# A change to a kernel

A Trainium2 kernel in raw Bass. Each change is traced through the code before it is run; then its result is given, and at the end why.

## The inputs

From the reference program:

~~~python
kernel_name = 'mk_cond_seq_d4_seqx_r8_6e42ae'
~~~

The reference program's inputs, by name, type and shape:

~~~text
x: float32 [32, 32, 256]
itok_B_1_2: int32 [32]
itok_B_17_1546: int32 [32]
_lenS: int32 [32]
L0_cond_W_down: float32 [3, 256, 128]
L0_cond_b_down: float32 [3, 128]
L0_cond_W_up: float32 [3, 128, 256]
L0_cond_b_up: float32 [3, 256]
L0_cond_gamma: float32 [3, 256]
L0_cond_beta: float32 [3, 256]
L1_cond_Wq: float32 [256, 256]
L1_cond_Wk: float32 [256, 256]
L1_cond_Wv: float32 [256, 256]
L1_cond_Wp: float32 [256, 256]
L1_cond_bp: float32 [256]
L1_cond_cW1: float32 [256, 1024]
L1_cond_cb1: float32 [1024]
L1_cond_cW2: float32 [1024, 256]
L1_cond_cb2: float32 [256]
L1_cond_mW1: float32 [512, 1024]
L1_cond_mb1: float32 [1024]
L1_cond_mW2: float32 [1024, 256]
L1_cond_mb2: float32 [256]
L2_cond_W_down: float32 [3, 256, 128]
L2_cond_b_down: float32 [3, 128]
L2_cond_W_up: float32 [3, 128, 256]
L2_cond_b_up: float32 [3, 256]
L2_cond_gamma: float32 [3, 256]
L2_cond_beta: float32 [3, 256]
L3_cond_W_down: float32 [3, 256, 128]
L3_cond_b_down: float32 [3, 128]
L3_cond_W_up: float32 [3, 128, 256]
L3_cond_b_up: float32 [3, 256]
L3_cond_ln_w: float32 [3, 256]
L3_cond_ln_b: float32 [3, 256]
~~~

## The kernel

This version passes the check below. Parts that the changes do not touch are left out, as marked.

~~~python
from contextlib import ExitStack
import concourse.bass as bass
from concourse import mybir
F32 = mybir.dt.float32
F32R = mybir.dt.float32r
I32 = mybir.dt.int32
U32 = mybir.dt.uint32
ALU = mybir.AluOpType
ACT = mybir.ActivationFunctionType
X_AXIS = mybir.AxisListType.X
P = 128
B, S, D = 32, 32, 256
N = B * S
R = 3
KD = D // P
HID = 4 * D
JT = HID // P
HALF = N // 2
G = HALF // P
WB = P // S
WIN = N // P
MESSY = (4, 5)
FULL = WIN - len(MESSY)
PASSES = FULL + 2 * len(MESSY)
ORDER = {0: (0, 1, 2, 3, 6, 7, 4, 5), 2: tuple(range(WIN)), 3: tuple(range(WIN))}
HALF_FULL = 4
LN_EPS = 1e-5
SCALE = float(D) ** -0.5
BD, GAMMA0, BETA0, GAMMA2, BETA2 = (0, 1, 2), 3, 5, 7, 9
PER_ROLE = 11
BP = PER_ROLE * R
CB1, CB2 = BP + KD, BP + KD + JT
MB1, MB2 = CB2 + KD, CB2 + KD + JT
ROWS = MB2 + KD
XSLOTS, YSLOTS, WSLOTS, TSLOTS = 3, 4, 4, 8
LOAD_BANKS = (2, 2, 1, 2, 1, 2, 1, 2)
PROJECT_BANKS, SCORE_BANKS = (0, 4), (2, 7)
PHASES = ((0, HALF), (HALF, HALF), (0, HALF), (HALF, HALF // 2), (HALF + HALF // 2, HALF // 2))
STAGE = 3
def full_column(c):
    return c if c < MESSY[0] else c - len(MESSY)
def row_column(c):
    return FULL + c - MESSY[0] if c in MESSY else full_column(c)
def role_columns(c):
    if c in MESSY:
        return [FULL + 2 * (c - MESSY[0]) + n for n in range(2)]
    return [full_column(c)]
def place_of(layer, c):
    return ORDER[layer].index(c)
def like_done(layer, c):
    return 1 + sum((d in MESSY) == (c in MESSY) for d in ORDER[layer][:place_of(layer, c)])
def passes_of(layer):
    return [(c, column) for c in ORDER[layer] for column in role_columns(c)]
def pass_of(layer, c):
    return [n for n, (d, _) in enumerate(passes_of(layer)) if d == c]
def plan():
    steps = [("order",), ("chunk_vecs",), ("fold_transpose", 0), ("fold_transpose", 1), ("vectors",), ("fold", 0, 0), ("load", 0, 0),
             ("fold", 0, 1), ("fold_low", 0)]
    first = (("up0", 1), ("center0", 2), ("down0", 0), ("load0", -1), ("turn0", 3))
    last_a = (("down2", 0), ("down3", 2), ("center2", 1), ("finish3", 4))
    last_b = (("load2", -1), ("up2", 0), ("turn2", 1), ("up3", 2))
    def tick0(t):
        for name, late in first:
            if 0 <= t - late < WIN:
                steps.append((name[:-1], 0, ORDER[0][t - late]))
    for t in range(7):
        tick0(t)
        if t == 0:
            steps.append(("rest",))
        if t == 2:
            steps.append(("seq_vecs",))
        if t in (2, 4):
            steps.append(("fold", 1, t // 4))
        if t == 5:
            steps.append(("fold_low", 1))
    steps.extend([("split", 0)])
    tick0(7)
    steps.extend([("project", 0)])
    tick0(8)
    steps.extend([("scores", 0)])
    tick0(9)
    steps.extend([("probs", 0), ("values", 0)])
    tick0(10)
    steps.extend([("split", 1), ("mix", 0), ("project", 1), ("weights", 0), ("values", 1), ("weights", 1),
                  ("scores", 1), ("probs", 1), ("weights", 2), ("weights", 3)])
    steps.extend([("hidden", 0, j) for j in range(4)])
    steps.extend([("codes",), ("mix", 1)])
    steps.extend([("hidden", 0, j) for j in range(4, 8)])
    steps.extend([("weights", 4), ("outer", 0, 0), ("weights", 5)])
    for j in range(JT):
        steps.append(("hidden", 1, j))
        if j in (1, 4):
            steps.append(("weights", 6 + (j == 4)))
    steps.extend([("outer", 1, 0), ("weights", 8)])
    for j in range(JT):
        steps.append(("hidden", 2, j))
        if j == 3:
            steps.append(("weights", 9))
    steps.extend([("outer", 2, 0)])
    starts = {0: 0, 1: 1, 2: 2, 3: 3, 4: 6, 5: 7, 6: 11, 7: 12}
    def half_tick(n):
        for name, late in (last_a, last_b)[n % 2]:
            for c, start in starts.items():
                if start == n // 2 - late:
                    steps.append((name[:-1], int(name[-1]), c))
    n = -1
    for phase in (3, 4):
        for unit in [("hidden", phase, j) for j in range(JT)] + [("outer", phase, q) for q in range(4)]:
            steps.append(unit)
            if unit != ("hidden", 3, 0):
                half_tick(n)
                n += 1
    while n < 2 * (starts[WIN - 1] + 5):
        half_tick(n)
        n += 1
    return steps
def build(nc, a, out):
    steps = plan()
    with ExitStack() as ctx:
        at = [(nc.sbuf_base + 31) // 32 * 32]
        def place(name, shape, dt, offset=None):
            size = 4
            for n in shape[1:]:
                size *= n
            size = (size + 31) // 32 * 32
            if offset is None:
                offset = at[0]
                at[0] += size
            return nc.alloc_sbuf_tensor_at(name, shape, dt, offset=offset)
        def sem(name):
            return ctx.enter_context(nc.semaphore(name))
        bank = [ctx.enter_context(nc.psum_tensor(f"bank{b}", [P, 512], F32)) for b in range(8)]
        scratch = at[0]
        roles_i = place("roles_i", [P, B], I32)
        roles = place("roles", [P, B], F32)
        lower = place("lower", [B, B], F32)
        same = place("same", [B, B], F32)
        is_role = place("is_role", [P, R, B], F32)
        more = place("more", [P, R + 1, 8], F32)
        seat = place("seat", [B, P], F32)
        seat2 = place("seat2", [B, P], F32)
        spread = place("spread", [B, 2, P], F32)
        sorts = place("sorts", [B, B], F32)
        at[0] = max(at[0], scratch + 4 * KD * HALF)
        ident = place("ident", [P, P], F32)
        count_row = place("count_row", [P, B], F32)
        four_row = place("four_row", [P, 8], F32)
        tok_col = place("tok_col", [P, 1], F32)
        part_col = place("part_col", [P, 1], F32)
        gelu_first = place("gelu_first", [P, 1], F32)
        part_col2 = place("part_col2", [P, 1], F32)
        row_col = place("row_col", [P, 1], F32)
        seq_col = place("seq_col", [P, 1], F32)
        seq_from = place("seq_from", [P, WB - 1], F32)
        past = place("past", [P, WB - 1], F32)
        power = place("power", [P, 1], F32)
        role_col_i = place("role_col_i", [B, 2], I32)
        role_col = place("role_col", [B, 1], F32)
        role_of = place("role_of", [B, R], F32)
        counts = place("counts", [P, R + 1], F32)
        fours = place("fours", [P, R + 1], F32)
        bounds = place("bounds", [P, R + 1], F32)
        in_four = place("in_four", [B, 1], F32)
        picks = place("picks", [B, 2, R], F32)
        range_of = place("range_of", [B, 2], F32)
        window_of = place("window_of", [B, FULL], F32)
        is_full = place("is_full", [B, 1], F32)
        rows_of = place("rows_of", [B, FULL], F32)
        over = place("over", [P, FULL], F32)
        chunk_role = place("chunk_role", [P, PASSES], F32)
        chunk_role_i = place("chunk_role_i", [P, PASSES], I32)
        taken = place("taken", [B, R], F32)
        left = place("left", [B, R], F32)
        big = place("big", [B, R], F32)
        left_big = place("left_big", [B, R], F32)
# ... lines 176 to 186 left out
        rest_values = place("rest_values", [B, 4], F32)
        from_row_i = place("from_row_i", [P, WIN], U32)
        rest_role = place("rest_role", [P, 2 * WB], F32)
        token_role_i = place("token_role_i", [P, 2], U32)
# ... lines 191 to 232 left out
        hot_rest = place("hot_rest", [P, 2 * WB], F32)
        hot = place("hot", [P, WIN, P], F32R)
        x1T = place("x1T", [P, KD, N], F32)
        cw1_at = at[0]
# ... lines 237 to 307 left out
        rest_ready = sem("rest_ready")
        role_hot_ready = sem("role_hot_ready")
        chunk_vecs_ps = sem("chunk_vecs_ps")
        seq_hot_ready = sem("seq_hot_ready")
        seq_vecs_ps = sem("seq_vecs_ps")
        seq_vecs_ready = sem("seq_vecs_ready")
        code_sorts_ready = sem("code_sorts_ready")
        codes_ps = sem("codes_ps")
        codes_ready = sem("codes_ready")
        normB_ready = sem("normB_ready")
        dots_copied = sem("dots_copied")
        xT_ps = sem("xT_ps")
        xA_ready = sem("xA_ready")
        downA_ps = sem("downA_ps")
        hA_ready = sem("hA_ready")
        hB_ready = sem("hB_ready")
        hA_raw = sem("hA_raw")
        hB_raw = sem("hB_raw")
        hA_kept = sem("hA_kept")
        hB_kept = sem("hB_kept")
        bu_late_ready = sem("bu_late_ready")
        upA_ps = sem("upA_ps")
        varA_ready = sem("varA_ready")
        rstdA_ready = sem("rstdA_ready")
        normA_ready = sem("normA_ready")
        normA_T_ps = sem("normA_T_ps")
        x1_window = sem("x1_window")
        x1_rest = sem("x1_rest")
        zB_ready = sem("zB_ready")
        zB_rest = sem("zB_rest")
        downB_ps = sem("downB_ps")
        upB_ps = sem("upB_ps")
        varB_ready = sem("varB_ready")
        rstdB_ready = sem("rstdB_ready")
        out_ready = sem("out_ready")
        values_ps = sem("values_ps")
        values_ready = sem("values_ready")
        x1_split = sem("x1_split")
        project_ps = sem("project_ps")
        y_ready = sem("y_ready")
        scores_ps = sem("scores_ps")
        dots_ready = sem("dots_ready")
        exp_ready = sem("exp_ready")
        probs_ready = sem("probs_ready")
        mix_ps = sem("mix_ps")
        ao_high = sem("ao_high")
        ao_ready = sem("ao_ready")
        hidden_ps = sem("hidden_ps")
        g_high = sem("g_high")
        g_ready = sem("g_ready")
        outer_ps = sem("outer_ps")
        cms_full_ready = sem("cms_full_ready")
        cms_high = sem("cms_high")
        cms_ready = sem("cms_ready")
        sum_ready = sem("sum_ready")
        x2_ready = sem("x2_ready")
        def lane_a(layer, c):
            return place_of(layer, c) + (WIN if layer else 0)
        def pass_a(layer, c):
            return [n + (PASSES if layer else 0) for n in pass_of(layer, c)]
        def like_a(layer, c):
            return like_done(layer, c) + ((len(MESSY) if c in MESSY else FULL) if layer else 0)
        def chain_bank(layer, c):
            if layer == 0:
                return 4 + place_of(0, c) % 3
            if layer == 2:
                return 4 + c % 2
            return 6 + c % 2 if c < 6 else 2 + c % 2
        def turn_bank(layer, c):
            return 7 if layer == 0 else chain_bank(2, c)
        def ring_bank(phase, j):
            return 2 + j % (3 if phase < 3 else 2)
        def x1_done(c):
            return (x1_rest, like_done(0, c)) if c in MESSY else (x1_window, KD * like_done(0, c))
        def zB_done(c):
            return (zB_rest, like_done(2, c)) if c in MESSY else (zB_ready, like_done(2, c))
        def first_final(c):
            return 1 + sum((c + 1) * P > tok for tok, _ in PHASES[3:])
        def half_of(phase):
            lo, width = PHASES[phase]
            return lo // HALF, slice(lo % HALF, lo % HALF + width)
        def rows(w, t):
            return a[w][t * P:(t + 1) * P, :]
        def four_tiles(w, t):
            return a[w][t * 4 * P:(t + 1) * 4 * P, :].rearrange("(k p) n -> p k n", p=P)
        def wide(slot):
            return stage[slot][:, :]
        def tiled(slot):
            return stage[slot][:, :].rearrange("p (k n) -> p k n", n=D)
        pieces = []
        for t in range(KD):
            pieces.append((rows("L1_cond_cW1", t), wide, [w[:, t, :] for w in cw1]))
        for t in range(2):
            pieces.append((four_tiles("L1_cond_cW2", t), tiled, [w[:, 4 * t:4 * t + 4, :] for w in cw2]))
        for t in range(2 * KD):
            pieces.append((rows("L1_cond_mW1", t), wide, [w[:, t, :] for w in mw1]))
        for t in range(2):
            pieces.append((four_tiles("L1_cond_mW2", t), tiled, [w[:, 4 * t:4 * t + 4, :] for w in mw2]))
        def filling(p):
            return (p + 2) % STAGE, (p + 2) // STAGE + 1
        down_w = {0: "L0_cond_W_down", 2: "L2_cond_W_down", 3: "L3_cond_W_down"}
        up_w = {0: "L0_cond_W_up", 2: "L2_cond_W_up", 3: "L3_cond_W_up"}
        block = ctx.enter_context(nc.Block())
        @block.sync
        def _(sp):
            sp.dma_start(roles_i[:, :], a["itok_B_1_2"].partition_broadcast(P)).then_inc(ids_in, 16)
            sp.dma_start(role_col_i[:, 0:1], a["itok_B_1_2"].rearrange("(b o) -> b o", o=1)).then_inc(ids_in, 16)
            sp.dma_start(role_col_i[:, 1:2], a["itok_B_17_1546"].rearrange("(b o) -> b o", o=1)).then_inc(ids_in, 16)
            for n, pair in enumerate((("L1_cond_Wq", "L1_cond_Wk"), ("L1_cond_Wv", "L1_cond_Wp"))):
                for m, w in enumerate(pair):
                    sp.dma_start(tiled(n)[:, KD * m:KD * (m + 1), :],
                                 a[w].rearrange("(k p) n -> p k n", p=P)).then_inc(stage_in[n], 16)
            def piece(p):
                slot, _ = filling(p)
                src, view, _ = pieces[p]
                if p == 1:
                    sp.wait_ge(wT_ps, 2)
                elif p == 2:
                    sp.wait_ge(fold_ps, KD)
                elif p > 2:
                    sp.wait_ge(w_ready, p - STAGE + 1)
                sp.dma_start(view(slot), src).then_inc(stage_in[slot], 16)
            role = {}
            def load_role(column):
                role[column] = sp.value_load(chunk_role_i[0:1, column:column + 1], min_val=0, max_val=R - 1)
            def adapter_weights(layer, n):
                c, column = passes_of(layer)[n]
                if layer == 3:
                    slot, down, up, done = n % WSLOTS, wdB, wuB, wB_in
                    if n >= WSLOTS:
                        sp.wait_ge(upB_ps, place_of(3, passes_of(3)[n - WSLOTS][0]) + 1)
                else:
                    i = n + (PASSES if layer else 0)
                    slot, down, up, done = i % WSLOTS, wdA, wuA, wA_in
                    if i >= WSLOTS:
                        user, m = (0, i - WSLOTS) if i - WSLOTS < PASSES else (2, i - WSLOTS - PASSES)
                        sp.wait_ge(upA_ps, lane_a(user, passes_of(user)[m][0]) + 1)
                r = role[column]
                sp.dma_start(down[slot][:, :, :],
                             a[down_w[layer]].rearrange("r (k p) n -> r p k n", p=P)[bass.ds(r, 1), :, :, :]
                             .rearrange("r p k n -> (r p) k n")).then_inc(done[slot], 16)
                sp.dma_start(up[slot][:, :],
                             a[up_w[layer]][bass.ds(r, 1), :, :].rearrange("r p n -> (r p) n")).then_inc(done[slot], 16)
            sp.wait_ge(constants, 2)
            for m, w in enumerate(("L0_cond_b_up", "L2_cond_b_up", "L3_cond_b_up")):
                sp.dma_start(bu_rows[0:2 * R, m, :],
                             a[w].unsqueeze(0).to_broadcast([2, R, D])).then_inc(bu_late_in if m else bu_in, 16)
            piece(0)
            sp.wait_ge(chunks_ready, 1)
            for n in range(PASSES):
                if n == FULL:
                    sp.wait_ge(rest_roles_ready, 1)
                load_role(passes_of(0)[n][1])
                adapter_weights(0, n)
                if n == 7:
                    piece(1)
            for name, w in (("gamma3", "L3_cond_ln_w"), ("beta3", "L3_cond_ln_b")):
                sp.dma_start(table[name][:, :, :], a[w].partition_broadcast(P)).then_inc(tables_in, 16)
            piece(2)
            piece(3)
            for n in range(WSLOTS):
                adapter_weights(2, n)
                adapter_weights(3, n)
            for p in range(4, len(pieces)):
                piece(p)
            for n in range(WSLOTS, PASSES):
                adapter_weights(2, n)
                adapter_weights(3, n)
        @block.tensor
        def _(pe):
            read = [None] * 8
            def take(b, done, value):
                if read[b]:
                    pe.wait_ge(*read[b])
                read[b] = (done, value)
            def split_matmul(dst, w, x, first, last):
                pe.matmul(dst, w[0], x[0], start=first, stop=False)
                pe.matmul(dst, w[0], x[1], start=False, stop=False)
                return pe.matmul(dst, w[1], x[0], start=False, stop=last)
            def vectors():
                pe.wait_ge(constants, 2)
                pe.wait_ge(vectors_in, (3 + 4 * KD) * 16)
                pe.wait_ge(mlp_vectors_in, 5 * 16)
                take(0, vectors_ready, 1)
                pe.transpose(bank[0][:, 0:ROWS], vec_rows[:, :], ident[0:ROWS, 0:ROWS]).then_inc(vectors_ps, 1)
            def find_order():
                pe.wait_ge(sorts_ready, 1)
                take(1, rows_in_ready, 1)
                pe.matmul(bank[1][:, 0:FULL], seat[:, :], rows_of[:, :], start=True, stop=True).then_inc(order_ps, 1)
            def rest():
                pe.wait_ge(rest_sorts_ready, 1)
                pe.wait_ge(spread_ready, 1)
                take(0, rest_ready, 1)
                pe.matmul(bank[0][:, 0:4], seat2[:, :], rest_values[:, :], start=True, stop=True)
                pe.matmul(bank[0][:, 8:8 + 2 * WB], spread[:, 0, :], sorts[:, 16:24],
                          start=True, stop=True).then_inc(rest_ps, 1)
            def chunk_vectors():
                pe.wait_ge(role_hot_ready, 1)
                pe.wait_ge(vectors_in, (3 + 4 * KD) * 16)
                take(5, chunk_vecs_ready, 1)
                pe.matmul(bank[5][:, 0:PER_ROLE * FULL], vec_rows[0:PER_ROLE * R, :],
                          role_pick[:, :, :].rearrange("p v c -> p (v c)"), start=True, stop=True).then_inc(chunk_vecs_ps, 1)
            def seq_vectors():
                pe.wait_ge(seq_hot_ready, 1)
                take(0, seq_vecs_ready, 1)
                pe.matmul(bank[0][:, 0:PER_ROLE * 2 * WB], vec_rows[0:PER_ROLE * R, :],
                          seq_pick[:, :, :].rearrange("p v c -> p (v c)"), start=True, stop=True).then_inc(seq_vecs_ps, 1)
            def codes_sorted():
                pe.wait_ge(code_sorts_ready, 1)
                take(6, codes_ready, 1)
                pe.matmul(bank[6][:, 0:B], spread[:, 1, :], sorts[:, :], start=True, stop=True).then_inc(codes_ps, 1)
            def fold_transpose(part):
                pe.wait_ge(constants, 2)
                for n, (slot, half) in ((0, (0, 0)), (1, (0, 1))) if part == 0 else ((2, (1, 0)),):
                    pe.wait_ge(stage_in[slot], 32)
                    take(2 + n, wT_ready, n + 1)
                    for i in range(KD):
                        for t in range(KD):
                            tr = pe.transpose(bank[2 + n][:, t * D + i * P:t * D + (i + 1) * P],
                                              tiled(slot)[:, KD * half + i, t * P:(t + 1) * P], ident[:, :])
                    tr.then_inc(wT_ps, 1)
            def fold(n, m):
                left, right = (("q", "k"), ("v", None))[n]
                if m == 0:
                    take(2 * n + 1, fold_ready, n + 1)
                    pe.wait_ge(wT_ready, 2 + n)
                for t in range(KD):
                    moving = wT[right][:, t, :] if right else tiled(1)[:, KD + t, :]
                    mm = pe.matmul(bank[2 * n + 1][:, m * D:(m + 1) * D], wT[left][:, t, m * P:(m + 1) * P],
                                   moving, start=(t == 0), stop=(t == KD - 1))
                if m == KD - 1:
                    mm.then_inc(fold_ps, 1)
            def load(layer, c):
                if layer:
                    return
                b = LOAD_BANKS[place_of(0, c)]
                n = place_of(0, c)
                take(b, xA_ready, n + 1)
                pe.wait_ge(x_in[n], 16)
                for m in range(KD):
                    tr = pe.transpose(bank[b][:, m * P:(m + 1) * P], x_tok[n][:, m * P:(m + 1) * P], ident[:, :])
                tr.then_inc(xT_ps, 1)
            def down(layer, c):
                b = chain_bank(layer, c)
                if layer == 0:
                    take(b, normA_ready, place_of(0, c) + 1)
                if layer == 3:
                    take(b, normB_ready, c + 1)
                    pe.wait_ge(*zB_done(c))
                    x, wd, w_in, turns, done = zB[c % XSLOTS], wdB, wB_in, pass_of(3, c), downB_ps
                else:
                    i = lane_a(layer, c)
                    if layer == 2:
                        take(b, *zB_done(c))
                    pe.wait_ge(xA_ready, i + 1)
                    x, wd, w_in, turns, done = xA[i % XSLOTS], wdA, wA_in, pass_a(layer, c), downA_ps
                if c == 0:
                    pe.wait_ge(bu_late_ready if layer else bu_ready, 1)
                pe.wait_ge(hot_ready, 1 if c < MESSY[0] else 2)
                for m in range(KD):
                    pe.matmul(bank[b][:, m * P:(m + 1) * P], x[:, m, :], ident[:, :], start=(m == 0), stop=False,
                              is_transpose=True, skip_group_check=True)
                pe.matmul(bank[b][:, 0:D], hot[:, c, :], bu[:, (0, 2, 3).index(layer), :], start=False, stop=True,
                          skip_group_check=True)
                for part, n in enumerate(turns):
                    pe.wait_ge(w_in[n % WSLOTS], 32 * (n // WSLOTS + 1))
                    for k in range(KD):
                        mm = pe.matmul(bank[b][:, D + part * P:D + (part + 1) * P], wd[n % WSLOTS][:, k, :], x[:, k, :],
                                       start=False, stop=(k == KD - 1), skip_group_check=True)
                mm.then_inc(done, 1)
            def up(layer, c):
                dst = bank[chain_bank(layer, c)][:, 0:D]
                if layer == 3:
                    pe.wait_ge(hB_kept if c in MESSY else hB_ready, like_done(3, c))
                    h, wu, turns, done = hB[c % XSLOTS], wuB, pass_of(3, c), upB_ps
                else:
                    i = lane_a(layer, c)
                    pe.wait_ge(hA_kept if c in MESSY else hA_ready, like_a(layer, c))
                    h, wu, turns, done = hA[i % XSLOTS], wuA, pass_a(layer, c), upA_ps
                for part, n in enumerate(turns):
                    mm = pe.matmul(dst, h[:, part, :], wu[n % WSLOTS][:, :], start=False, stop=(n == turns[-1]),
                                   skip_group_check=True)
                mm.then_inc(done, 1)
            def turn(layer, c):
                b, i = turn_bank(layer, c), lane_a(layer, c)
                if layer == 0:
                    take(b, *x1_done(c))
                pe.wait_ge(normA_ready, i + 1)
                for m in range(KD):
                    tr = pe.transpose(bank[b][:, m * P:(m + 1) * P], yA[i % YSLOTS][:, m * P:(m + 1) * P], ident[:, :])
                tr.then_inc(normA_T_ps, 1)
            def values(h):
                pe.wait_ge(fold_ready, 2)
                pe.wait_ge(x1_split, h + 1)
                for q in range(2):
                    take(2 + q, values_ready, 2 * h + q + 1)
                    for n in (2 * q, 2 * q + 1):
                        for k in range(KD):
                            mm = split_matmul(bank[2 + q][:, n % 2 * D:(n % 2 + 1) * D],
                                              [v[:, k, n * P:(n + 1) * P] for v in x1], [v[:, k, :] for v in wvp],
                                              k == 0, k == KD - 1)
                    mm.then_inc(values_ps, 1)
            def pair(base, w, x, done, read_by, h):
                for m in range(KD):
                    take(base + m, read_by, KD * h + m + 1)
                    for k in range(KD):
                        mm = split_matmul(bank[base + m][:, :], [v[:, k, m * P:(m + 1) * P] for v in w],
                                          [v[:, k, :] for v in x], k == 0, k == KD - 1)
                    mm.then_inc(done, 1)
            def project(h):
                pe.wait_ge(fold_ready, 1)
                pe.wait_ge(x1_split, h + 1)
                pair(PROJECT_BANKS[h], wqk, x1, project_ps, y_ready, h)
            def scores(h):
                pe.wait_ge(y_ready, KD * (h + 1))
                take(SCORE_BANKS[h], dots_copied, h + 1)
                for n in range(G):
                    for k in range(KD):
                        mm = pe.matmul(bank[SCORE_BANKS[h]][:, n * P:(n + 1) * P], y_T[:, k, n * P:(n + 1) * P],
                                       x1T[:, k, h * HALF + n * P:h * HALF + (n + 1) * P],
                                       start=(k == 0), stop=(k == KD - 1))
                mm.then_inc(scores_ps, 1)
            def mix(h):
                pe.wait_ge(values_ready, 2 * (h + 1))
                pe.wait_ge(probs_ready, h + 1)
                for m in range(KD):
                    take(m, ao_ready, KD * h + m + 1)
                    for n in range(G):
                        mm = pe.matmul(bank[m][:, n * P:(n + 1) * P], values_tok[h][:, n, m * P:(m + 1) * P],
                                       probs_T[:, n, :], start=True, stop=True)
                    mm.then_inc(mix_ps, 1)
# ... lines 639 to 681 left out
        def _(act):
# ... lines 683 to 694 left out
            def chunk_vectors():
                act.wait_ge(chunk_vecs_ps, 1)
                act.copy(chunk_vecs[:, :, :].rearrange("p v c -> p (v c)"),
                         bank[5][:, 0:PER_ROLE * FULL]).then_inc(chunk_vecs_ready, 1)
            def seq_vectors():
                act.wait_ge(seq_vecs_ps, 1)
                act.copy(seq_vecs[:, :, :].rearrange("p v c -> p (v c)"),
                         bank[0][:, 0:PER_ROLE * 2 * WB]).then_inc(seq_vecs_ready, 1)
            def vectors():
                act.wait_ge(vectors_ps, 1)
                act.copy(vecs[:, :], bank[0][:, 0:ROWS]).then_inc(vectors_ready, 1)
            def fold_transpose(part):
                for n, w in ((0, "q"), (1, "k")) if part == 0 else ((2, "v"),):
                    act.wait_ge(wT_ps, n + 1)
                    act.copy(wT[w][:, :, :].rearrange("p t n -> p (t n)"), bank[2 + n][:, :]).then_inc(wT_ready, 1)
            def fold(n, m):
                if m < KD - 1:
                    return
                act.wait_ge(fold_ps, n + 1)
                act.copy((wqk, wvp)[n][0][:, :, :].rearrange("p k n -> p (k n)"), bank[2 * n + 1][:, :]).then_inc(fold_high, 1)
            def load(layer, c):
                if layer:
                    return
                n = place_of(0, c)
                act.wait_ge(xT_ps, n + 1)
                if n >= XSLOTS:
                    act.wait_ge(downA_ps, n - XSLOTS + 1)
                act.copy(xA[n % XSLOTS][:, :, :].rearrange("p k n -> p (k n)"),
                         bank[LOAD_BANKS[n]][:, 0:D]).then_inc(xA_ready, 1)
            def down(layer, c):
# ... lines 725 to 735 left out
                kind = (0, 2, 3).index(layer)
                if c not in MESSY:
                    act.activation(dst[:, 0, :], bank[chain_bank(layer, c)][:, D:D + P], ACT.Gelu,
                                   bias=chunk_vecs[:, BD[kind], full_column(c):full_column(c) + 1]).then_inc(done, 1)
# ... lines 740 to 745 left out
            def turn0(c):
                if c in MESSY:
                    return
                act.wait_ge(normA_T_ps, place_of(0, c) + 1)
                for m in range(KD):
                    src = bank[turn_bank(0, c)][:, m * P:(m + 1) * P]
                    ins = act.activation(x1T[:, m, c * P:(c + 1) * P], src, ACT.Identity,
                                         bias=chunk_vecs[:, BETA0 + m, full_column(c):full_column(c) + 1],
                                         scale=chunk_vecs[:, GAMMA0 + m, full_column(c):full_column(c) + 1])
                    ins.then_inc(x1_window, 1)
            def turn2(c):
                if c in MESSY:
                    return
                act.wait_ge(normA_T_ps, lane_a(2, c) + 1)
                if c >= XSLOTS:
                    act.wait_ge(downB_ps, c - XSLOTS + 1)
                for m in range(KD):
                    ins = act.activation(zB[c % XSLOTS][:, m, :], bank[turn_bank(2, c)][:, m * P:(m + 1) * P],
                                         ACT.Identity,
                                         bias=chunk_vecs[:, BETA2 + m, full_column(c):full_column(c) + 1],
                                         scale=chunk_vecs[:, GAMMA2 + m, full_column(c):full_column(c) + 1])
                ins.then_inc(zB_ready, 1)
            def values(h):
                for q in range(2):
                    act.wait_ge(values_ps, 2 * h + q + 1)
                    act.copy(values_tok[h][:, 2 * q:2 * q + 2, :].rearrange("p g n -> p (g n)"),
                             bank[2 + q][:, :]).then_inc(values_ready, 1)
            def project(h):
                if h:
                    act.wait_ge(scores_ps, h)
                for m in range(KD):
                    act.wait_ge(project_ps, KD * h + m + 1)
                    act.copy(y_T[:, m, :], bank[PROJECT_BANKS[h] + m][:, :]).then_inc(y_ready, 1)
            def scores(h):
                act.wait_ge(dots_ready, h + 1)
                act.activation(weighed[:, :, :].rearrange("p g n -> p (g n)"),
                               dots[:, :, :].rearrange("p g n -> p (g n)"), ACT.Exp, scale=SCALE).then_inc(exp_ready, 1)
            def mix(h):
                for m in range(KD):
                    act.wait_ge(mix_ps, KD * h + m + 1)
                    act.activation(ao[h][0][:, m, :], bank[m][:, :], ACT.Identity,
                                   bias=vecs[:, BP + m:BP + m + 1]).then_inc(ao_high, 1)
            def hidden(phase, j):
                n, width = phase * JT + j, PHASES[phase][1]
                b = ring_bank(phase, j)
                act.wait_ge(hidden_ps, n + 1)
                bias = vecs[:, (CB1 if phase < 2 else MB1) + j:(CB1 if phase < 2 else MB1) + j + 1]
                if n >= 2:
                    act.wait_ge(g_ready, n - 1)
                act.activation(g_full[n % 2][:, 0:width], bank[b][:, 0:width], ACT.Gelu, bias=bias)
                if phase and j == 0:
                    act.wait_ge(outer_ps, KD * phase)
                act.activation(g[0][:, j, 0:width], bank[b][:, 0:width], ACT.Gelu,
                               bias=bias).then_inc(g_high, 1)
            def outer(phase, part):
                if phase < 2:
                    if phase:
                        act.wait_ge(outer_ps, 2 * KD)
                    for m in range(KD):
                        act.wait_ge(cms_full_ready, KD * phase + m + 1)
                        act.copy(cms[phase][0][:, m, :], cms_full[:, m, :]).then_inc(cms_high, 1)
# ... lines 807 to 814 left out
        def _(dve):
            own = [0]
            def link(ins):
                own[0] += 1
                ins.then_inc(dve_own, 1)
                dve.wait_ge(dve_own, own[0])
            def then(ins):
                own[0] += 1
                ins.then_inc(dve_own, 1)
                dve.wait_ge(dve_own, own[0] - 1)
# ... lines 825 to 879 left out
            def find_order():
                dve.wait_ge(order_ps, 1)
                dve.tensor_scalar(from_row_i[:, 0:FULL], bank[1][:, 0:FULL], tok_col[:, 0:1], None,
                                  ALU.add).then_inc(rows_in_ready, 1)
                link(dve.tensor_scalar(hot_col[:, :], chunk_role[:, 0:FULL], role_row_of[:, 0:1], None, ALU.is_equal))
                dve.tensor_copy(hot[:, 0:MESSY[0], :], hot_col[:, 0:MESSY[0]].unsqueeze(2)
                                .to_broadcast([P, MESSY[0], P])).then_inc(hot_ready, 1)
# ... lines 887 to 913 left out
            def rest():
                dve.wait_ge(rest_ps, 1)
                dve.tensor_scalar(from_row_i[:, FULL:WIN], bank[0][:, 0:2], tok_col[:, 0:1], None,
                                  ALU.add).then_inc(rest_rows_ready, 1)
                link(dve.tensor_scalar(rest_role[:, :], bank[0][:, 8:8 + 2 * WB], 0.0, float(R - 1), ALU.max, ALU.min))
# ... lines 919 to 932 left out
                dve.tensor_copy(hot[:, MESSY[0]:MESSY[1] + 1, :].rearrange("p w (j s) -> p (w j) s", s=S),
                                hot_rest[:, :].unsqueeze(2).to_broadcast([P, 2 * WB, S]))
                dve.tensor_copy(hot[:, MESSY[1] + 1:WIN, :], hot_col[:, MESSY[0]:FULL].unsqueeze(2)
                                .to_broadcast([P, FULL - MESSY[0], P])).then_inc(hot_ready, 1)
            def sort_codes():
                dve.tensor_scalar(full_window[:, :], window_of[:, :], is_full[:, 0:1], None, ALU.mult)
                link(dve.tensor_scalar(full_seat[:, :], count_row[0:B, 0:WB], in_four[:, 0:1], None, ALU.is_equal))
                for lo, first, n in ((0, 0, 4), (24, 4, 2)):
                    ins = dve.tensor_tensor(sorts[:, lo:lo + WB * n].rearrange("p (w j) -> p w j", j=WB),
                                            full_window[:, first:first + n].unsqueeze(2).to_broadcast([B, n, WB]),
                                            full_seat[:, :].unsqueeze(1).to_broadcast([B, n, WB]), ALU.mult)
                ins.then_inc(code_sorts_ready, 1)
            def targets():
                dve.wait_ge(codes_ps, 1)
                link(dve.tensor_copy(codes[:, :], bank[6][:, 0:B]))
                dve.wait_ge(vectors_ready, 1)
                for m in range(KD):
                    ins = dve.tensor_scalar(target[:, m, :], codes[:, :], (part_col, part_col2)[m][:, 0:1],
                                            vecs[:, CB2 + m:CB2 + m + 1], ALU.is_equal, ALU.add)
                ins.then_inc(codes_ready, 1)
            def first_bias():
                dve.wait_ge(bu_in, 16)
                dve.tensor_copy(bu_high[:, 0, :], bu_rows[:, 0, :]).then_inc(bu_high_ready, 1)
                dve.wait_ge(bu_high_ready, 1)
                dve.scalar_tensor_tensor(out=bu[:, 0, :], in0=bu_high[:, 0, :].bitcast(F32), scalar=low_row[:, 0:1],
                                         in1=bu_rows[:, 0, :], op0=ALU.mult, op1=ALU.add).then_inc(bu_ready, 1)
            def fold(n):
                dve.wait_ge(fold_high, n + 1)
                w = (wqk, wvp)[n]
                dve.tensor_tensor(w[1][:, :, :].rearrange("p k n -> p (k n)"), bank[2 * n + 1][:, :],
                                  w[0][:, :, :].rearrange("p k n -> p (k n)").bitcast(F32),
                                  ALU.subtract).then_inc(fold_ready, 1)
            def late_biases():
                dve.wait_ge(bu_late_in, 2 * 16)
                dve.tensor_copy(bu_high[:, 1:R, :], bu_rows[:, 1:R, :]).then_inc(bu_high_ready, 1)
                dve.wait_ge(bu_high_ready, 2)
                dve.scalar_tensor_tensor(out=bu[:, 1:R, :], in0=bu_high[:, 1:R, :].bitcast(F32),
                                         scalar=low_row[:, 0:1], in1=bu_rows[:, 1:R, :],
                                         op0=ALU.mult, op1=ALU.add).then_inc(bu_late_ready, 1)
            def weights(p):
                slot, fill = filling(p)
                _, view, parts = pieces[p]
                if p == 2:
                    late_biases()
                if p == 4:
                    dve.wait_ge(mix_ps, 2 * KD)
                if p == 8:
                    dve.wait_ge(hidden_ps, 2 * JT)
                dve.wait_ge(stage_in[slot], 16 * fill + (16 if slot < 2 else 0))
                dve.tensor_copy(parts[0], view(slot)).then_inc(w_high, 1)
            def moments(y, st, mv, var, k, done):
                link(dve.bn_stats(st[:, k, :], y))
                link(dve.bn_aggr(mv[:, k, :], st[:, k, :]))
                dve.tensor_scalar(var[:, k, 0:1], mv[:, k, 1:2], LN_EPS, None, ALU.add).then_inc(done, 1)
            role = {}
            def load(layer, c):
                if layer == 0:
                    return
                i = lane_a(2, c)
                dve.wait_ge(x2_ready, KD * first_final(c))
                dve.wait_ge(downA_ps, i - XSLOTS + 1)
                dve.tensor_scalar(xA[i % XSLOTS][:, :, :], x1T[:, :, c * P:(c + 1) * P], 0.0, 1.0,
                                  ALU.max, ALU.min).then_inc(xA_ready, 1)
            def down(layer, c):
                if c not in MESSY:
                    return
                if layer == 3:
                    dve.wait_ge(hB_raw, like_done(3, c))
                    h, done = hB[c % XSLOTS], hB_kept
                else:
                    dve.wait_ge(hA_raw, like_a(layer, c))
                    h, done = hA[lane_a(layer, c) % XSLOTS], hA_kept
                h = h[:, :, :].rearrange("p k (j s) -> p (k j) s", s=S)
                dve.tensor_tensor(h, h, keep[:, c - MESSY[0], :, :].rearrange("p k j -> p (k j)").unsqueeze(2)
                                  .to_broadcast([P, 2 * WB, S]), ALU.mult).then_inc(done, 1)
            def turn(layer, c):
                if c not in MESSY:
                    return
                dve.wait_ge(normA_T_ps, lane_a(layer, c) + 1)
# ... lines 1012 to 1024 left out
            def up(layer, c):
                if layer == 3:
                    dve.wait_ge(upB_ps, c + 1)
                    moments(bank[chain_bank(3, c)][:, 0:D], statsB, mvB, rstdB, c % YSLOTS, varB_ready)
                else:
                    i = lane_a(layer, c)
                    k = i % YSLOTS
                    y = bank[chain_bank(layer, c)][:, 0:D]
                    dve.wait_ge(upA_ps, i + 1)
                    moments(y, statsA, mvA, rstdA, k, varA_ready)
            def center(layer, c):
                i = lane_a(layer, c)
                k = i % YSLOTS
                dve.wait_ge(rstdA_ready, i + 1)
                if i >= YSLOTS:
                    dve.wait_ge(normA_T_ps, i - YSLOTS + 1)
                dve.tensor_scalar(yA[k][:, :], bank[chain_bank(layer, c)][:, 0:D], mvA[:, k, 0:1], rstdA[:, k, 1:2],
                                  ALU.subtract, ALU.mult).then_inc(normA_ready, 1)
            def finish(layer, c):
                k = c % YSLOTS
                if c == 0:
                    dve.wait_ge(tables_in, 2 * 16)
                if c in MESSY:
                    if c == MESSY[0]:
                        dve.wait_ge(token_tables_in, 2 * len(MESSY) * 16)
                    gamma, beta = (token_table[name][c - MESSY[0]][:, :] for name in ("gamma3", "beta3"))
                else:
                    r = role[full_column(c)]
                    gamma, beta = (table[name][:, bass.ds(r, 1), :].rearrange("p r n -> p (r n)")
                                   for name in ("gamma3", "beta3"))
                dve.wait_ge(rstdB_ready, c + 1)
                if c >= YSLOTS:
                    dve.wait_ge(out_done[k], 16 * (c // YSLOTS))
                dve.scalar_tensor_tensor(out=yB[k][:, :], in0=bank[chain_bank(3, c)][:, 0:D], scalar=mvB[:, k, 0:1],
                                         in1=gamma, op0=ALU.subtract, op1=ALU.mult).then_inc(normB_ready, 1)
                dve.wait_ge(normB_ready, c + 1)
                dve.scalar_tensor_tensor(out=yB[k][:, :], in0=yB[k][:, :], scalar=rstdB[:, k, 1:2],
                                         in1=beta, op0=ALU.mult, op1=ALU.add).then_inc(out_ready, 1)
            def split(h):
                dve.wait_ge(x1_window, KD * (HALF_FULL if h == 0 else FULL))
                if h:
                    dve.wait_ge(x1_rest, len(MESSY))
                if h:
                    dve.wait_ge(project_ps, KD * h)
                    dve.wait_ge(values_ps, 2 * h)
                src = x1T[:, :, h * HALF:(h + 1) * HALF]
                link(dve.tensor_copy(x1[0][:, :, :], src))
                dve.tensor_tensor(x1[1][:, :, :], src, x1[0][:, :, :].bitcast(F32), ALU.subtract).then_inc(x1_split, 1)
            def scores(h):
                dve.wait_ge(scores_ps, h + 1)
                for q in range(WB):
                    lo, hi = S * q, S * (q + 1)
                    src = bank[SCORE_BANKS[h]][lo:hi, :].rearrange("p (g n) -> p g n", n=P)
                    ins = dve.tensor_copy(dots[lo:hi, :, :], src[:, :, lo:hi])
                ins.then_inc(dots_copied, 1)
                dve.wait_ge(dots_copied, h + 1)
                link(dve.tensor_reduce(peak[:, :], dots[:, :, :], X_AXIS, ALU.max))
                dve.tensor_tensor(dots[:, :, :], dots[:, :, :], peak[:, :].unsqueeze(2).to_broadcast([P, G, S]),
                                  ALU.subtract).then_inc(dots_ready, 1)
            def soften(h):
                dve.wait_ge(exp_ready, h + 1)
                link(dve.tensor_reduce(total[:, :], weighed[:, :, :], X_AXIS, ALU.add))
                link(dve.reciprocal(inv_total[:, :], total[:, :]))
                link(dve.tensor_tensor(probs[:, :, :], weighed[:, :, :],
                                       inv_total[:, :].unsqueeze(2).to_broadcast([P, G, S]), ALU.mult))
                if h:
                    dve.wait_ge(mix_ps, KD * h)
                else:
                    dve.wait_ge(constants, 3)
                for q in range(WB):
                    lo, hi = S * q, S * (q + 1)
                    ins = dve.transpose(probs_T[lo:hi, :, lo:hi], probs[lo:hi, :, :])
                ins.then_inc(probs_ready, 1)
            def mix(h):
                for m in range(KD):
                    dve.wait_ge(ao_high, KD * h + m + 1)
                    dve.scalar_tensor_tensor(out=ao[h][1][:, m, :], in0=bank[m][:, :],
                                             scalar=vecs[:, BP + m:BP + m + 1], in1=ao[h][0][:, m, :].bitcast(F32),
                                             op0=ALU.add, op1=ALU.subtract).then_inc(ao_ready, 1)
            def hidden(phase, j):
                n, width = phase * JT + j, PHASES[phase][1]
                dve.wait_ge(g_high, n + 1)
                dve.tensor_tensor(g[1][:, j, 0:width], g_full[n % 2][:, 0:width], g[0][:, j, 0:width].bitcast(F32),
                                  ALU.subtract).then_inc(g_ready, 1)
                if n < FULL:
                    role[n] = dve.value_load(chunk_role_i[0:1, n:n + 1], min_val=0, max_val=R - 1)
            def outer(phase, part):
                if phase > 2 and part < 3:
                    return
                h = phase % 2
                if phase < 2:
                    if phase:
                        dve.wait_ge(sum_ready, KD)
                    for m in range(KD):
                        dve.wait_ge(outer_ps, KD * phase + m + 1)
                        dve.tensor_tensor(cms_full[:, m, :].rearrange("p (b s) -> p b s", s=S),
                                          bank[m][:, :].rearrange("p (b s) -> p b s", s=S),
                                          target[:, m, h * (B // 2):(h + 1) * (B // 2)].unsqueeze(2).to_broadcast([P, B // 2, S]),
                                          ALU.add).then_inc(cms_full_ready, 1)
                    for m in range(KD):
                        dve.wait_ge(cms_high, KD * phase + m + 1)
                        dve.tensor_tensor(cms[h][1][:, m, :], cms_full[:, m, :], cms[h][0][:, m, :].bitcast(F32),
                                          ALU.subtract).then_inc(cms_ready, 1)
                else:
                    lo, width = PHASES[phase]
                    dve.wait_ge(sum_ready, KD * (lo // HALF + 1))
                    for m in range(KD):
                        dve.wait_ge(outer_ps, KD * phase + m + 1)
                        part = x1T[:, m, lo:lo + width]
                        dve.scalar_tensor_tensor(out=part, in0=bank[m][:, 0:width],
                                                 scalar=vecs[:, MB2 + m:MB2 + m + 1], in1=part,
                                                 op0=ALU.add, op1=ALU.add).then_inc(x2_ready, 1)
            find_windows()
            do = {"order": lambda: (find_order(), sort_rest(), first_bias(), sort_codes()), "fold_low": fold, "rest": rest,
                   "codes": targets,
                  "weights": weights, "load": load, "down": down, "turn": turn, "up": up, "center": center, "finish": finish,
                  "split": split, "scores": scores, "probs": soften, "mix": mix,
                  "hidden": hidden, "outer": outer}
            for name, *args in steps:
                if name in do:
                    do[name](*args)
        @block.gpsimd
        def _(pool):
            own = [0]
            def link(ins):
                own[0] += 1
                ins.then_inc(pool_own, 1)
                pool.wait_ge(pool_own, own[0])
            def iota(dst, pattern, base=0, mult=0):
                return pool.iota(dst, pattern, base=base, channel_multiplier=mult,
                                 allow_small_or_imprecise_dtypes=True)
            iota(part_col[:, :], [[0, 1]], 0, 1)
            iota(seq_from[:, :], [[S, WB - 1]], S, 0)
            iota(third_row[:, :], [[R, PER_ROLE + 1]])
            iota(count_row[:, :], [[1, B]])
            iota(four_row[:, :], [[WB, 8]], WB - 1, 0)
            pool.memset(counts[:, :], 0.0)
            link(pool.memset(bounds[:, :], 0.0))
            pool.memset(bounds[:, R:R + 1], float(FULL))
            iota(row_col[:, :], [[0, 1]], 0, S).then_inc(constants, 1)
            pool.memset(power[:, :], -0.5)
            link(pool.memset(ident[:, :], 0.0))
            pool.memset(bu_rows[:, :, :], 0.0)
            pool.affine_select(out=ident[:, :], in_=ident[:, :], compare_op=ALU.not_equal, fill=1.0, base=0,
                               pattern=[[-1, P]], channel_multiplier=1).then_inc(constants, 1)
            iota(part_col2[:, :], [[0, 1]], P, 1)
            for row, w, n in ((BP, "L1_cond_bp", KD), (CB1, "L1_cond_cb1", JT), (CB2, "L1_cond_cb2", KD),
                              (MB1, "L1_cond_mb1", JT), (MB2, "L1_cond_mb2", KD)):
                pool.dma_start(vec_rows[row:row + n, :], a[w].rearrange("(n p) -> n p", p=P)).then_inc(mlp_vectors_in, 16)
            def weights(p):
                slot, _ = filling(p)
                _, view, parts = pieces[p]
                pool.wait_ge(w_high, p + 1)
                pool.tensor_tensor(parts[1], view(slot), parts[0].bitcast(F32), ALU.subtract).then_inc(w_ready, 1)
            def gather(c):
                n, column = place_of(0, c), row_column(c)
                pool.indirect_dma_start(
                    out=x_tok[n][:, :], out_offset=None, in_=a["x"].rearrange("b s d -> (b s) d"),
                    in_offset=bass.IndirectOffsetOnAxis(ap=from_row_i[:, column:column + 1], axis=0)
                    ).then_inc(x_in[n], 16)
            def find_order():
                pool.wait_ge(rows_in_ready, 1)
                for c in ORDER[0][0:FULL]:
                    gather(c)
                    if c == 3:
                        pool.memset(probs_T[:, :, :], 0.0).then_inc(constants, 1)
            def rest():
                pool.wait_ge(rest_rows_ready, 1)
                for c in MESSY:
                    gather(c)
            def fold_low(n):
                if n == 0:
                    return
                pool.wait_ge(token_roles_ready, 1)
                for name, w in (("gamma3", "L3_cond_ln_w"), ("beta3", "L3_cond_ln_b")):
                    for m in range(len(MESSY)):
                        pool.indirect_dma_start(
                            out=token_table[name][m][:, :], out_offset=None, in_=a[w],
                            in_offset=bass.IndirectOffsetOnAxis(ap=token_role_i[:, m:m + 1], axis=0)
                            ).then_inc(token_tables_in, 16)
            def rstd(var, k, ready, n, done):
                pool.wait_ge(ready, n)
                pool.tensor_tensor(var[:, k, 1:2], var[:, k, 0:1], power[:, :], ALU.pow).then_inc(done, 1)
            def up(layer, c):
                if layer == 3:
                    rstd(rstdB, c % YSLOTS, varB_ready, c + 1, rstdB_ready)
                else:
                    i = lane_a(layer, c)
                    rstd(rstdA, i % YSLOTS, varA_ready, i + 1, rstdA_ready)
            def finish(layer, c):
                column = row_column(c)
                pool.wait_ge(out_ready, c + 1)
                pool.indirect_dma_start(
                    out=out.rearrange("b s d -> (b s) d"),
                    out_offset=bass.IndirectOffsetOnAxis(ap=from_row_i[:, column:column + 1], axis=0),
                    in_=yB[c % YSLOTS][:, :], in_offset=None,
                    bounds_check=N - 1, oob_is_err=False).then_inc(out_done[c % YSLOTS], 16)
            def outer(phase, part):
                if phase < 2:
                    for m in range(KD):
                        pool.wait_ge(cms_full_ready, KD * phase + m + 1)
                        half = x1T[:, m, phase * HALF:(phase + 1) * HALF]
                        pool.tensor_tensor(half, half, cms_full[:, m, :], ALU.add).then_inc(sum_ready, 1)
            do = {"order": find_order, "rest": rest, "fold_low": fold_low, "weights": weights, "up": up, "finish": finish, "outer": outer}
            for name, *args in steps:
                if name in do:
                    do[name](*args)
            for k in range(YSLOTS):
                pool.wait_ge(out_done[k], 16 * len(range(k, WIN, YSLOTS)))
def kernel(**inputs):
    import numpy as np
    import concourse.bacc as bacc
    from concourse.bass_utils import run_bass_kernel_spmd
    nc = bacc.Bacc("TRN2", target_bir_lowering=False, num_devices=1)
    arrays, aps = {}, {}
    for name, value in inputs.items():
        if name == "_lenS":
            continue
        v = np.ascontiguousarray(value)
        arrays[f"in_{name}"] = v
        aps[name] = nc.dram_tensor(f"in_{name}", v.shape, mybir.dt.from_np(v.dtype), kind="ExternalInput").ap()
    out = nc.dram_tensor("out", (B, S, D), F32, kind="ExternalOutput").ap()
    build(nc, aps, out)
    return run_bass_kernel_spmd(nc, [arrays], core_ids=[0]).results[0]["out"]
~~~

## The check

Each version is built for the chip and then run in the instruction-level simulator with its race detector on. The run must end, and the outputs must be finite and agree with the reference within bounds. A version can fail by a data race, a semaphore race, a deadlock, NaN or inf, wrong values, a read of memory that it has not written, or a refusal by the build. The simulator fills memory that was never written with NaN and refuses most reads of bytes that still belong to an earlier tile.

## Change 1, to the kernel above

~~~diff
--- before.py
+++ after.py
@@ -22,7 +22,7 @@
 MESSY = (4, 5)
 FULL = WIN - len(MESSY)
 PASSES = FULL + 2 * len(MESSY)
-ORDER = {0: (0, 1, 2, 3, 6, 7, 4, 5), 2: tuple(range(WIN)), 3: tuple(range(WIN))}
+ORDER = {0: tuple(range(WIN)), 2: tuple(range(WIN)), 3: tuple(range(WIN))}
 HALF_FULL = 4
 LN_EPS = 1e-5
 SCALE = float(D) ** -0.5
@@ -455,7 +455,7 @@
             piece(0)
             sp.wait_ge(chunks_ready, 1)
             for n in range(PASSES):
-                if n == FULL:
+                if passes_of(0)[n] == (MESSY[0], FULL):
                     sp.wait_ge(rest_roles_ready, 1)
                 load_role(passes_of(0)[n][1])
                 adapter_weights(0, n)
@@ -1184,7 +1184,7 @@
                     ).then_inc(x_in[n], 16)
             def find_order():
                 pool.wait_ge(rows_in_ready, 1)
-                for c in ORDER[0][0:FULL]:
+                for c in (d for d in ORDER[0] if d not in MESSY):
                     gather(c)
                     if c == 3:
                         pool.memset(probs_T[:, :, :], 0.0).then_inc(constants, 1)
~~~

### Trace

1. Hunks, in order.
   - `ORDER[0]` becomes 0..7. This moves `place_of`, `passes_of(0)`, `x_tok`/`x_in` slots, xA/hA/yA slots and banks 4-7.
   - The SP wait on `rest_roles_ready` moves from n == 6 to the pass equal to `(MESSY[0], FULL)`.
   - The Pool gathers in `find_order` now run over the non-messy windows of ORDER[0].

2. SP passes by hand: 0-3 are (c, c); 4 is (4,6), 5 is (4,7), 6 is (5,8), 7 is (5,9), 8 is (6,4), 9 is (7,5). Does the tuple ever match? `FULL` is 6, so pass 4 equals (4,6) and the wait precedes the first load of columns 6-9. Columns 4 and 5 are read later, after `chunks_ready`. Closed.

3. Can SP now stall PE for ever at n=4? SP has already issued passes 0-3 and the bias DMAs. PE runs `rest` right after tick 0, which needs only pass 0. DVE's `rest` follows `rest_ps`. The place where `rest_roles_ready` is incremented is left out, but the step driving it stays at tick 0, before any `down` of window 4. No cycle shows in the printed lines.

4. Weight slots: `adapter_weights(0, n)` waits on the up of pass n-4. n=4,5 wait `upA_ps` 1,2; n=6,7 wait 3,4; n=8,9 reuse slots 0,1, last held by window 4, and wait `lane_a(0,4)+1` = 5. Down of window 4 is at tick 4 (ups 0,1 at ticks 1,2); window 5 at tick 5 (ups 2,3 at ticks 3,4); window 6 at tick 6 (up 4 at tick 5). Layer 2 pass 0 has i=10, slot 2, user pass 6 = window 5, wait 6. Readers wait 64 for passes 4-7 and 96 for 8-9. Both directions are closed.

5. Gathers: Pool issues 0,1,2,3,6,7 into `x_tok` slots with the same numbers, then 4,5 in `rest` after `rest_rows_ready`. Is the memset lost? c == 3 is still met, so `constants` reaches 3 for `soften`. Each `x_in[n]` gets one 16, and `load` waits on its own n. Old slot numbers 6,7 are now filled early; the `x_tok` placement is left out, so an overlay there cannot be judged.

6. Are the messy operands ready earlier? Down of window 4 waits `hot_ready` 2, incremented in `rest` at tick 0. `seq_vecs` is stepped at tick 2, before ACT's down at tick 4. The `seq_pick` build and messy ACT down are left out. DVE's `down` waits `hA_raw` at `like_a` = 1 then 2, and increments `hA_kept`; PE's `up` waits `hA_kept` 1, 2. Window 6 waits `hA_ready` at 1+4 = 5, window 7 at 6. The counts fit.

7. Bank 7 in `turn`: take for window 3 leaves (`x1_window`, 8). Window 4 waits that and leaves (`x1_rest`, 1); window 5 leaves 2; window 6 waits `x1_rest` 2 and leaves (`x1_window`, 10); window 7 waits 10 and leaves 12, which `scores(1)` waits. ACT increments in FIFO order, so 8 means windows 0-3. Every handover between the ACT and DVE readers is waited.

8. Chain banks stay 4,5,6,4,5,6,4,5 by place, guarded by `normA_ready`, which follows the same order. Load banks remain place-based, guarded by `xA_ready`. `codes` still takes bank 6 after place 5. xA, yA and statistics slots index by lane, and `center` waits `normA_T_ps` i-3.

9. Does `split(0)` read unfinished columns? It waits `x1_window` 8, windows 0-3, exactly columns 0-511. `split(1)` waits 12 and `x1_rest` 2. Both follow their turns in steps: window 3 turns at tick 6, window 7 at tick 10.

10. Deadlock near attention: DVE does split(0), then turn 4 at tick 7 (`normA_T_ps` 5), turn 5 at tick 8, then scores(0). PE's turn 5 needs `x1_rest` 1 from tick 7, and turn 6 at tick 9 needs 2 from tick 8. PE's turn 7 needs ACT's turn 6, which follows ACT's Exp of scores(0); DVE makes those dots from PE scores already issued. No circle. `up` on Pool follows at most its own lanes, and the token-table gathers stay at tick 5.

11. Weighing: the visible layer-0 slot and lane indices derive from `ORDER`, and the two constants that assumed messy-last were both rewritten. The riskiest new access is SP's read of `chunk_role_i` column 6 at pass 4, closed by `sp.wait_ge(rest_roles_ready, 1)`; next is bank 7 passing from DVE back to ACT, closed by take on `x1_rest` 2. The remaining doubt lies in the omitted lines. The forecast is a pass.

Verdict before the run: it passes the check (chance of passing: 88 in 100).

### Result

The version passed the check. It also gave the right result on a Trainium2 chip.

## Why change 1 passed

A near version read memory that it had not written, or went out of bounds:

~~~text
RuntimeError: Attempt to read data for sbuf tensor from_row_i_102 (id: 59) accessed memory that's uninitialized
~~~

From that version to this one:

~~~diff
--- before.py
+++ after.py
@@ -1185,5 +1185,5 @@
             def find_order():
                 pool.wait_ge(rows_in_ready, 1)
-                for c in ORDER[0][0:FULL]:
+                for c in (d for d in ORDER[0] if d not in MESSY):
                     gather(c)
                     if c == 3:
~~~

With `ORDER[0]` now `tuple(range(WIN))`, the easiest place to break was Pool's early gather loop. `find_order` on Pool waits only `rows_in_ready`, which DVE raises after writing `from_row_i[:, 0:FULL]`, columns 0 to 5. Columns 6 and 7 are written later, in DVE's `rest`, which raises `rest_rows_ready`.

`row_column` sends windows 0 to 3 to columns 0 to 3, windows 6 and 7 to 4 and 5, and windows 4 and 5 to 6 and 7. The line `for c in (d for d in ORDER[0] if d not in MESSY):` therefore reads only columns 0 to 5. Windows 4 and 5 are left to Pool's `rest`, behind its wait on `rest_rows_ready`.

The near version kept `ORDER[0][0:FULL]`, now windows 0 to 5. Its gather of window 4 reads column 6 before Pool has waited for the write. The message names `from_row_i` as uninitialized; that the read was window 4's, the first such, is likely, since no column is printed. That loop would also gather 4 and 5 twice and 6 and 7 never, leaving `x_in[6]` at 0 (not run). The old order ended in 4, 5, so the slice held only full windows. The rule, written columns before their gather, comes from the code and the message.

The trace in hindsight. The forecast was right. Step 5 decided it: gathers 0, 1, 2, 3, 6, 7 first, then 4 and 5 after `rest_rows_ready`, one increment of 16 per `x_in[n]`. It did not name `from_row_i` columns 6 and 7, and step 11 ranked `chunk_role_i` column 6 as the riskiest read instead, though the near run shows the gather as a real break.



Steps 3, 5 and 6 left doubts on omitted lines: where `rest_roles_ready` is raised, where `x_tok` lies, the `seq_pick` build and the messy part of ACT's `down`. The simulator pass shows that none of these failed there; the right result on the chip is a separate run that agrees.

To carry over. When a processing order changes, recheck each slice that used a position in the old order to mean a kind of item, and map each item to its index column to see which semaphore covers that column's write before the gather reads it.
